# A change to a kernel

A Trainium2 kernel in raw Bass. Each change is traced through the code before it is run; then its result is given, and at the end why.

## The inputs

From the reference program:

~~~python
kernel_name = 'mk_gnn_preln_d2_gnn_r32_10fe89'
~~~

The reference program's inputs, by name, type and shape:

~~~text
x: float32 [50000, 128]
src: int32 [50000]
dst: int32 [50000]
edge_attr_64: float32 [50000, 64]
L0_gnn_Wq: float32 [128, 128]
L0_gnn_bq: float32 [128]
L0_gnn_Wk: float32 [128, 128]
L0_gnn_bk: float32 [128]
L0_gnn_Wv: float32 [128, 128]
L0_gnn_bv: float32 [128]
L0_gnn_Wskip: float32 [128, 128]
L0_gnn_bskip: float32 [128]
L1_gnn_W_kernel: float32 [128, 256]
L1_gnn_W_bias: float32 [256]
L1_gnn_We_kernel: float32 [64, 128]
L1_gnn_We_bias: float32 [128]
~~~

## The kernel

This version passes the check below. Parts that the changes do not touch are left out, as marked.

~~~python
from contextlib import ExitStack
import numpy as np
import concourse.bass as bass
from concourse import mybir
from concourse.alu_op_type import AluOpType as ALU
F32 = mybir.dt.float32
BF16 = mybir.dt.bfloat16
I32 = mybir.dt.int32
ACT = mybir.ActivationFunctionType
AX_X = mybir.AxisListType.X
N, D, E, HEADS, DE = 50000, 128, 50000, 4, 64
CH = D // HEADS
NODES = 100
TILES = N // NODES
WIN = 128
B = 10
BATCHES = TILES // B
PAIRS = B // 2
BH = B * HEADS
FIRST = PAIRS - 1
EPS = 1e-5
BIG = 3.0e38
SCALE = 1.0 / float(np.sqrt(CH))
ROWS = 125
EROWS = E // ROWS
TG = TILES // ROWS
RSQRT_BITS = float(0x5F3759DF)
NEWTON = 3
N_IDX, N_SEG, N_STAT, N_TILE, N_MID, N_FIN = 4, 3, 4 + 3 * NEWTON, 3 * PAIRS, 4, 4 * PAIRS
N_OUT = 3 * PAIRS
STAT_STEPS = N_STAT + 1
T_DVE = (STAT_STEPS + 8, STAT_STEPS + 6)
T_ACT = (3, 2)
T_PE = (2, 2)
C_DVE = (STAT_STEPS + 16, STAT_STEPS + 4)
C_ACT = (4, 2)
C_PE = (5, 2)
NEVER = 2.0 * TILES
class Batch:
    def __init__(self, off, i=None):
        self.off, self.i = off, i
    def plus(self, n):
        return Batch(self.off + n, self.i)
# ... lines 44 to 49 left out
    def count(self, per, n):
        return self.off * per + n if self.known else self.i * (2 * per) + (self.off * per + n)
    def half(self, per, n):
        return (self.off // 2) * per + n if self.known else self.i * per + ((self.off // 2) * per + n)
def wait(eng, sem, value):
    if isinstance(value, int) and value <= 0:
        return
    eng.wait_ge(sem, value)
def pairs_ahead(k, j):
    return k.plus(j // PAIRS), j % PAIRS
def exists(k):
    return not k.known or 0 <= k.off < BATCHES
def steps(eng, body, first, last):
    inner = first + 3
    rounds = (last - 2 - inner) // 2
    for n in range(first, inner):
        body(Batch(n))
    with eng.Fori(0, rounds) as i:
        for n in (inner, inner + 1):
            body(Batch(n, i))
    for n in range(inner + 2 * rounds, last + 1):
        body(Batch(n))
def build(nc, x, edges, ea, Wq, bq, Wk, bk, Wv, bv, Ws, bs, W1, b1, We, be, out):
    x1 = nc.dram_tensor("x1_rows", (N, D), F32, kind="Internal").ap()
    starts_dram = nc.dram_tensor("window_starts", (2 * TG, ROWS), I32, kind="Internal").ap()
    with ExitStack() as ctx:
        def sb(name, shape, dt=F32):
            return ctx.enter_context(nc.sbuf_tensor("sb_" + name, shape, dt))
        def bank(name):
            return ctx.enter_context(nc.psum_tensor("ps_" + name, [128, 512], F32))
        def sem(name):
            return ctx.enter_context(nc.semaphore(name))
# ... lines 82 to 87 left out
        w0 = sb("w0", [128, 4, D])
# ... lines 89 to 100 left out
        cmp1 = sb("cmp1", [ROWS, TG, EROWS])
# ... lines 102 to 115 left out
        unsorted = sb("unsorted", [1, 3])
        tile_no = sb("tile_no", [1, TILES])
        zeros = sb("zeros", [1, TILES])
        run_len = sb("run_len", [1, TILES])
        is_long = sb("is_long", [1, TILES])
        later = sb("later", [1, TILES])
        later_min = sb("later_min", [1, TILES])
        chunk_lo = sb("chunk_lo", [1, TILES])
        chunk_hi = sb("chunk_hi", [1, TILES])
        long_count_f = sb("long_count_f", [1, 1])
# ... lines 126 to 162 left out
        shift = sb("shift", [128, 2, 2 * B])
        hn = sb("hn", [NODES, 2, 2, D])
        hs = sb("hs", [128, 2, 2, D])
        hT = sb("hT", [128, 2, 2, 2, 128])
        qkv = sb("qkv", [128, 2, B, 3 * D])
        prod = sb("prod", [128, 2, D])
        alpha = sb("alpha", [128, 2, 128])
# ... lines 170 to 183 left out
        ps_hT, ps_qkv = banks[0:2], banks[2:4]
# ... lines 185 to 200 left out
        list_step = sem("list_step")
# ... lines 202 to 258 left out
        L0, L1 = Layer(0), Layer(1)
# ... lines 260 to 288 left out
        def _(sp):
# ... lines 290 to 316 left out
            def windows(k):
                p = k.par
                wait(sp, L0.idx, k.plus(-2).count(N_IDX, 2))
                sp.wait_ge(starts_in, 16)
                for t in range(B):
                    start = sp.value_load(starts[0:1, bass.ds(k.count(B, t), 1)], min_val=0, max_val=E - WIN)
                    sp.dma_start(rows_i[t:t + 1, p, :],
                                 edges[bass.ds(start, WIN), :].rearrange("(o e) two -> o (e two)", o=1)
                                 ).then_inc(L0.win[p], 16)
            def features(k):
                p = k.par
                wait(sp, L1.agg, k.plus(-2).count(B, B))
                sp.wait_ge(starts_in, 16)
                for t in range(B):
                    start = sp.value_load(starts[0:1, bass.ds(k.count(B, t), 1)], min_val=0, max_val=E - WIN)
                    sp.dma_start(eaw[:, p, t, 0:DE], ea[bass.ds(start, WIN), :]).then_inc(L1.ea[p], 16)
            def nodes(L, k, table, part):
                p = k.par
                first, last = ((0, 2 * FIRST), (2 * FIRST, B))[part]
                wait(sp, L.tile, k.plus(-2).count(N_TILE, 3 * last // 2))
                rows = table[bass.ds(k.count(B * NODES, first * NODES), (last - first) * NODES), :]
                sp.dma_start(xn[:, p, first:last, :], rows.rearrange("(t n) d -> n t d", n=NODES)
                             ).then_inc(L.xn[part][p], 16)
# ... lines 340 to 344 left out
            def step(L, table, to, done, per, k):
                if exists(k.plus(1)):
                    nodes(L, k.plus(1), table, 1)
                    if L is L1:
                        features(k.plus(1))
                if L is L0 and exists(k.plus(3)):
                    windows(k.plus(3))
                if exists(k.plus(2)):
                    nodes(L, k.plus(2), table, 0)
                if exists(k.plus(-1)):
                    store(L, k.plus(-1), to, done, per)
            windows(Batch(0))
            for part in (0, 1):
                nodes(L0, Batch(0), x, part)
            nodes(L0, Batch(1), x, 0)
            windows(Batch(1))
            windows(Batch(2))
            steps(sp, lambda k: step(L0, x, x1, L0.fin, N_FIN, k), 0, BATCHES)
            def long_rows(L, S, table):
                def before(i, tile, n):
                    sp.wait_ge(S.dve_tile, i * T_DVE[S.n])
                    sp.sem_inc(S.go, 1)
                    sp.dma_start(xn[:, 0, 0, :], table[bass.ds(tile * NODES, NODES), :]).then_inc(S.rows, 16)
                return before
# ... lines 369 to 445 left out
        def _(dve):
# ... lines 447 to 499 left out
            dve.wait_ge(bias_step, 3)
            dve.tensor_tensor(bres[:, 1, :], bres[:, 0, :], bpart[:, 1, :], ALU.subtract).then_inc(bias_step, 1)
            dve.wait_ge(bias_step, 4)
            dve.tensor_copy(bpart[:, 2, :], bres[:, 1, :]).then_inc(bias_step, 1)
# ... lines 504 to 506 left out
            def list_long_tiles():
                lo = starts[0:1, TILES:2 * TILES]
                hi = starts[0:1, TILES + 1:2 * TILES + 1]
                dve.wait_ge(starts_in, 16)
                dve.tensor_tensor(run_len[:], hi, starts[0:1, 0:TILES], ALU.subtract)
                dve.tensor_scalar(chunk_lo[:], lo, 1.0 / ROWS, -1.0, ALU.mult, ALU.add)
                dve.tensor_scalar(chunk_hi[:], hi, 1.0 / ROWS, 2.0, ALU.mult, ALU.add)
                dve.wait_ge(falls_summed, 1)
                dve.tensor_scalar(unsorted[:, 0:1], ps_mT[0:1, 0:1], 1.0, None, ALU.min).then_inc(list_step, 1)
                dve.wait_ge(list_step, 4)
                dve.tensor_scalar(unsorted[:, 1:2], unsorted[:, 0:1], -1.0, 1.0, ALU.mult, ALU.add)
                dve.tensor_scalar(unsorted[:, 2:3], unsorted[:, 0:1], float(EROWS), None, ALU.mult)
                dve.tensor_scalar(is_long[:], run_len[:], float(WIN), unsorted[:, 0:1], ALU.is_gt, ALU.max
                                  ).then_inc(list_step, 1)
                dve.wait_ge(list_step, 5)
                dve.tensor_scalar(first_chunk[:], chunk_lo[:], 0.0, unsorted[:, 1:2], ALU.max, ALU.mult)
                dve.tensor_scalar(end_chunk[:], chunk_hi[:], unsorted[:, 2:3], float(EROWS), ALU.max, ALU.min
                                  ).then_inc(list_step, 1)
                dve.tensor_reduce(long_count_f[:], is_long[:], AX_X, ALU.add).then_inc(list_step, 1)
                dve.tensor_scalar(later[:], is_long[:], -NEVER, NEVER, ALU.mult, ALU.add).then_inc(list_step, 1)
                dve.wait_ge(list_step, 8)
                dve.tensor_copy(long_count[:], long_count_f[:]).then_inc(list_step, 1)
                dve.tensor_tensor(later[:], later[:], tile_no[:], ALU.add).then_inc(list_step, 1)
                dve.wait_ge(list_step, 10)
                dve.tensor_tensor_scan(later_min[:, ::-1], zeros[:, ::-1], later[:, ::-1], 2 * NEVER,
                                       ALU.add, ALU.min).then_inc(list_step, 1)
                dve.wait_ge(list_step, 11)
                dve.tensor_scalar(next_long[:], later_min[:], float(TILES - 1), None, ALU.min).then_inc(list_step, 1)
            def idx_rows(k):
                p = k.par
                dve.wait_ge(L0.win[p], k.half(16 * B, 16 * B))
                wait(dve, L0.turned_idx, k.plus(-2).count(1, 1))
                wait(dve, L0.spread, k.plus(-2).count(1, 1))
                pairs = rows_i[:, p, :].rearrange("b (e two) -> b e two", two=2)
                dve.tensor_copy(rows_f[:, p, 0, :], pairs[:, :, 0]).then_inc(L0.idx, 1)
                dve.tensor_scalar(rows_f[:, p, 1, :], pairs[:, :, 1], n0tab[:, bass.ds(k.count(1, 0), 1)], None,
                                  ALU.subtract).then_inc(L0.idx, 1)
            def idx_cols(k):
                dve.wait_ge(L0.turned_idx, k.count(1, 1))
                cols = bass.ds(k.count(B, 0), B)
                dve.tensor_copy(src_all[:, cols], ps_misc[:, 0:B]).then_inc(L0.idx, 1)
                dve.tensor_copy(drel_all[:, cols], ps_misc[:, B:2 * B]).then_inc(L0.idx, 1)
            def gather_cols(L, k):
                dve.wait_ge(L0.idx, k.count(N_IDX, 3))
                wait(dve, L.gat[k.par], k.half(16 * B, 0))
                dve.tensor_scalar(src_idx[:, k.par, :], src_all[:, bass.ds(k.count(B, 0), B)], 0, None, ALU.add
                                  ).then_inc(L.cols, 1)
            def segment_mask(k):
                p = k.par
                dve.wait_ge(L0.spread, k.count(1, 1))
                wait(dve, L0.seg, k.plus(-1).count(N_SEG, N_SEG))
                dve.tensor_copy(drep[:], ps_misc[0:BH, 0:WIN]).then_inc(L0.seg, 1)
                dve.wait_ge(L0.seg, k.count(N_SEG, 1))
                dve.tensor_tensor(dne[:], drep[:, 1:WIN], drep[:, 0:WIN - 1], ALU.not_equal).then_inc(L0.seg, 1)
                dve.wait_ge(L0.seg, k.count(N_SEG, 2))
                dve.tensor_scalar(segm[:, p, 1:WIN], dne[:], -BIG, None, ALU.mult).then_inc(L0.seg, 1)
            def members(L, k, first, last, used):
                p, tiles = k.par, last - first
                dve.wait_ge(L0.idx, k.count(N_IDX, 4))
                wait(dve, L.agg, used)
                dve.tensor_tensor(member[:, p, first:last, :],
                                  drel_all[:, bass.ds(k.count(B, first), tiles)].unsqueeze(2)
                                  .to_broadcast([128, tiles, NODES]),
                                  iota[:].unsqueeze(1).to_broadcast([128, tiles, NODES]), ALU.is_equal
                                  ).then_inc(L.member, 1)
            def source_stats(L, k):
                p = k.par
                dve.wait_ge(L.gat[p], k.half(16 * B, 16 * B))
                wait(dve, L.stat, k.plus(-2).count(N_STAT, 1))
                for t in range(B):
                    ins = dve.bn_stats(st[:, p, B + t, :], xs[:, p, t, :])
                ins.then_inc(L.bn, 1)
            def node_stats(L, k, part):
                p = k.par
                first, last = ((0, 2 * FIRST), (2 * FIRST, B))[part]
                dve.wait_ge(L.xn[part][p], k.half(16, 16))
                if part == 0:
                    wait(dve, L.stat, k.plus(-2).count(N_STAT, 1))
                for t in range(first, last):
                    ins = dve.bn_stats(st[0:NODES, p, t, :], xn[:, p, t, :])
                if part == 1:
                    ins.then_inc(L.bn, 1)
# ... lines 589 to 612 left out
            def stat_step(L, k, n):
                if n == 0:
                    dve.wait_ge(L.bn, k.count(2, 2))
                    wait(dve, L.shift, k.plus(-1).count(1, 1))
                else:
                    dve.wait_ge(L.stat, k.count(N_STAT, n))
                if n == N_STAT - 1:
                    wait(dve, L.relu, k.plus(-2).count(2 * B, 2 * B))
                stat_math(n, k.par, slice(0, 2 * B)).then_inc(L.shift if n == N_STAT else L.stat, 1)
            def all_stats(L, k):
                source_stats(L, k)
                node_stats(L, k, 0)
                node_stats(L, k, 1)
                for n in range(N_STAT + 1):
                    stat_step(L, k, n)
# ... lines 628 to 636 left out
            def below_max(k):
                p = k.par
                dve.wait_ge(L0.maxT, k.count(1, 1))
                wait(dve, L0.exp, k.plus(-1).count(1, 1))
                dve.tensor_tensor(dl[:], alpha[:, p, 0:BH], ps_misc[:, 0:BH], ALU.subtract).then_inc(L0.mid, 1)
            def weigh(k):
                p = k.par
                dve.wait_ge(L0.exp, k.count(1, 1))
                wait(dve, L0.agg, k.plus(-2).count(PAIRS, PAIRS))
                split = dict(h=HEADS)
                dve.tensor_tensor(vw[:, p, :, 0:D].rearrange("e t (h c) -> e t h c", **split),
                                  qkv[:, p, :, 2 * D:3 * D].rearrange("e t (h c) -> e t h c", **split),
                                  vw[:, p, :, D:D + HEADS].unsqueeze(3).to_broadcast([128, B, HEADS, CH]),
                                  ALU.mult).then_inc(L0.mid, 1)
            def pair_scores(k, j):
                p = k.par
                dve.wait_ge(L0.dv, k.count(PAIRS, j + 1))
                dve.wait_ge(L0.qkv_sb, k.count(B, 2 * j + 2))
                wait(dve, L0.tile, k.count(N_TILE, 3 * j))
                t2 = slice(2 * j, 2 * j + 2)
                dve.tensor_tensor(prod[:], ps_dv[:, 2 * D:4 * D].rearrange("e (t c) -> e t c", t=2),
                                  qkv[:, p, t2, D:2 * D], ALU.mult).then_inc(L0.tile, 1)
                if j == 0:
                    wait(dve, L0.fin, k.plus(-2).count(N_FIN, N_FIN))
                dve.tensor_tensor(xsk[:, p, t2, :], xn[:, p, t2, :],
                                  ps_dv[0:NODES, 0:2 * D].rearrange("e (t c) -> e t c", t=2), ALU.add
                                  ).then_inc(L0.tile, 1)
                dve.wait_ge(L0.tile, k.count(N_TILE, 3 * j + 1))
                if j == 0:
                    wait(dve, L0.mid, k.plus(-2).count(N_MID, 3))
                dve.tensor_reduce(alpha[:, p, 2 * HEADS * j:2 * HEADS * (j + 1)],
                                  prod[:].rearrange("e t (h c) -> e (t h) c", h=HEADS), AX_X, ALU.add
                                  ).then_inc(L0.tile, 1)
            def out_step(k, j, n):
                p = k.par
                t2 = slice(2 * j, 2 * j + 2)
                a = ps_pair[j % 2][0:NODES, 0:2 * (D + 4)].rearrange("n (t c) -> n t c", t=2)
                if n == 0:
                    dve.wait_ge(L0.agg, k.count(PAIRS, j + 1))
                wait(dve, L0.fin, k.count(N_FIN, 4 * j + n))
                if n == 0:
                    dve.tensor_scalar(den[:], a[:, :, D:D + HEADS], 1e-16, None, ALU.add).then_inc(L0.fin, 1)
                elif n == 1:
                    dve.reciprocal(rden[:], den[:]).then_inc(L0.fin, 1)
                elif n == 2:
                    dve.tensor_tensor(att[:].rearrange("n t (h c) -> n t h c", h=HEADS),
                                      a[:, :, 0:D].rearrange("n t (h c) -> n t h c", h=HEADS),
                                      rden[:].unsqueeze(3).to_broadcast([NODES, 2, HEADS, CH]), ALU.mult
                                      ).then_inc(L0.fin, 1)
                else:
                    if j == 0:
                        wait(dve, L0.stored[p], k.half(16, 0))
                        dve.wait_ge(L0.tile, k.count(N_TILE, N_TILE))
                    dve.tensor_tensor(xo[:, p, t2, :], att[:], xsk[:, p, t2, :], ALU.add).then_inc(L0.fin, 1)
            def step0(k):
                this, prev, nxt, nxt2 = (exists(k.plus(n)) for n in (0, -1, 1, 2))
                def out_and_stats(j, first):
                    for n in range(4):
                        if prev:
                            out_step(k.plus(-1), j, n)
                        if nxt and first is not None and first + n <= N_STAT:
                            stat_step(L0, k.plus(1), first + n)
                if this:
                    segment_mask(k)
                if nxt2:
                    idx_rows(k.plus(2))
                if prev:
                    pair_scores(k.plus(-1), PAIRS - 1)
                if nxt2:
                    idx_cols(k.plus(2))
                    gather_cols(L0, k.plus(2))
                if nxt:
                    node_stats(L0, k.plus(1), 0)
                if prev:
                    segment_max(k.plus(-1))
                if nxt:
                    node_stats(L0, k.plus(1), 1)
                    stat_step(L0, k.plus(1), 0)
                if this:
                    pair_scores(k, 0)
                if nxt:
                    stat_step(L0, k.plus(1), 1)
                if prev:
                    below_max(k.plus(-1))
                if nxt:
                    for n in (2, 3):
                        stat_step(L0, k.plus(1), n)
                if prev:
                    weigh(k.plus(-1))
                if nxt:
                    stat_step(L0, k.plus(1), 4)
                if this:
                    pair_scores(k, 1)
                out_and_stats(0, 5)
                for n in range(9, STAT_STEPS):
                    if nxt:
                        stat_step(L0, k.plus(1), n)
                    if this and n == 10:
                        pair_scores(k, 2)
                out_and_stats(1, None)
                out_and_stats(2, None)
                if this:
                    pair_scores(k, 3)
                if nxt:
                    members(L0, k.plus(1), 0, 6, k.plus(-1).count(PAIRS, 3))
                out_and_stats(3, None)
                out_and_stats(4, None)
                if nxt:
                    members(L0, k.plus(1), 6, B, k.plus(-1).count(PAIRS, PAIRS))
                if nxt2:
                    source_stats(L0, k.plus(2))
            for n in range(2):
                idx_rows(Batch(n))
                idx_cols(Batch(n))
                gather_cols(L0, Batch(n))
            list_long_tiles()
            members(L0, Batch(0), 0, 6, 0)
            members(L0, Batch(0), 6, B, 0)
            all_stats(L0, Batch(0))
            source_stats(L0, Batch(1))
            steps(dve, step0, 0, BATCHES)
            def sum_step(k, j, n):
                p, q = k.par, (k.par * PAIRS + j) % 2
                t2 = slice(2 * j, 2 * j + 2)
                a = ps_self[q][0:NODES, 0:2 * D].rearrange("n (t c) -> n t c", t=2)
                m = ps_msg[q][0:NODES, 0:2 * (D + 4)].rearrange("n (t c) -> n t c", t=2)
                if n == 0:
                    dve.wait_ge(L1.qkv, k.count(B, 2 * j + 2))
                    wait(dve, L1.tile, k.count(N_OUT, 3 * j))
                    dve.tensor_tensor(yself[:], xn[:, p, t2, :], a, ALU.add).then_inc(L1.tile, 1)
                elif n == 1:
                    dve.tensor_scalar(deg[:], m[:, :, D:D + 1], 1.0, None, ALU.max).then_inc(L1.tile, 1)
                else:
                    dve.wait_ge(L1.tile, k.count(N_OUT, 3 * j + 2))
                    if j == 0:
                        wait(dve, L1.stored[p], k.half(16, 0))
                    for t in range(2):
                        ins = dve.scalar_tensor_tensor(xo[:, p, 2 * j + t, :], m[:, t, 0:D], deg[:, t, :],
                                                       yself[:, t, :], ALU.mult, ALU.add)
                    ins.then_inc(L1.tile, 1)
# ... lines 777 to 805 left out
                def before(i, tile, n):
                    base = i * T_DVE[S.n]
                    dve.wait_ge(S.rows, i * 16)
                    dve.bn_stats(st[0:NODES, 0, 0, :], xn[:, 0, 0, :]).then_inc(S.dve_tile, 1)
                    for m in range(STAT_STEPS):
                        dve.wait_ge(S.dve_tile, base + (1 + m))
                        stat_math(m, 0, slice(0, 1)).then_inc(S.dve_tile, 1)
                    dve.memset(acc[:], 0.0).then_inc(S.dve_tile, 1)
                    dve.memset(run_max[:], -BIG).then_inc(S.dve_tile, 1)
                    dve.wait_ge(S.pe_tile, i * T_PE[S.n] + 2)
                    if S is S0:
                        ins = dve.tensor_tensor(xsk[:, 0, 0, :], xn[:, 0, 0, :], ps_dv[0:NODES, 0:D], ALU.add)
                    else:
                        ins = dve.tensor_tensor(yself[:, 0, :], xn[:, 0, 0, :], ps_self[0][0:NODES, 0:D], ALU.add)
                    ins.then_inc(S.dve_tile, 1)
# ... lines 821 to 913 left out
        def _(act):
            def relu_pair(L, k, j, freed_sem, freed):
                p, q = k.par, (k.par * PAIRS + j) % 2
                if j == 0:
                    act.wait_ge(L.shift, k.count(1, 1))
                wait(act, freed_sem, freed)
                for t in range(2):
                    n = 2 * j + t
                    nc.scalar.activation(hn[:, q, t, :], xn[:, p, n, :], ACT.Relu,
                                         scale=rstd[0:NODES, p, n:n + 1], bias=shift[0:NODES, p, n:n + 1]
                                         ).then_inc(L.relu, 1)
                    nc.scalar.activation(hs[:, q, t, :], xs[:, p, n, :], ACT.Relu,
                                         scale=rstd[:, p, B + n:B + n + 1], bias=shift[:, p, B + n:B + n + 1]
                                         ).then_inc(L.relu, 1)
            def copy_hT(k, j):
                q = (k.par * PAIRS + j) % 2
                act.wait_ge(L0.hT, k.count(PAIRS, j + 1))
                wait(act, L0.dv, k.count(PAIRS, j - 1))
                src = ps_hT[q][:, :].rearrange("c (t s n) -> c t s n", t=2, s=2)
                nc.scalar.copy(hT[:, q, :, 0, 0:NODES], src[:, :, 0, 0:NODES])
                nc.scalar.copy(hT[:, q, :, 1, :], src[:, :, 1, :]).then_inc(L0.hT_sb, 1)
            def copy_qkv(k, j):
                p = k.par
                for t in range(2 * j, 2 * j + 2):
                    act.wait_ge(L0.qkv, k.count(B, t + 1))
                    if t == 0:
                        wait(act, L0.mid, k.plus(-2).count(N_MID, 4))
                    nc.scalar.copy(qkv[:, p, t, :], ps_qkv[t % 2][:, 0:3 * D]).then_inc(L0.qkv_sb, 1)
            def copy_memberT(k, g):
                t, n = 4 * g, min(4, B - 4 * g)
                act.wait_ge(L0.mT, k.count(3, g + 1))
                if g == 0:
                    wait(act, L0.dv, k.plus(-2).count(PAIRS, PAIRS))
                nc.scalar.copy(memberT[:, k.par, t:t + n, :],
                               ps_mT[0:NODES, 0:n * WIN].rearrange("n (t e) -> n t e", e=WIN)).then_inc(L0.mT_sb, 1)
            def exps(k):
                p = k.par
                act.wait_ge(L0.mid, k.count(N_MID, 3))
                wait(act, L0.agg, k.plus(-2).count(PAIRS, PAIRS))
                nc.scalar.activation(vw[:, p, :, D:D + HEADS], dl[:].rearrange("e (t h) -> e t h", h=HEADS),
                                     ACT.Exp, scale=SCALE).then_inc(L0.exp, 1)
            def step0(k):
                this, prev = exists(k), exists(k.plus(-1))
                for j in range(PAIRS):
                    ahead, a = pairs_ahead(k, j + 2)
                    if exists(ahead) and (this or a >= 2):
                        relu_pair(L0, ahead, a, L0.hT, ahead.count(PAIRS, a - 1))
                    ahead, a = pairs_ahead(k, j + 1)
                    if exists(ahead) and (this or a >= 1):
                        copy_hT(ahead, a)
                    if this and j == 0:
                        copy_memberT(k, 1)
                    if this:
                        copy_qkv(k, j)
                    if this and j == 0:
                        copy_memberT(k, 2)
                    if prev and j == 1:
                        exps(k.plus(-1))
                if exists(k.plus(1)):
                    copy_memberT(k.plus(1), 0)
# ... lines 974 to 995 left out
                def before(i, tile, n):
                    act.wait_ge(S.dve_tile, i * T_DVE[S.n] + (1 + STAT_STEPS))
                    nc.scalar.activation(hn[:, 0, 0, :], xn[:, 0, 0, :], ACT.Relu, scale=rstd[0:NODES, 0, 0:1],
                                         bias=shift[0:NODES, 0, 0:1]).then_inc(S.act_tile, 1)
                    act.wait_ge(S.pe_tile, i * T_PE[S.n] + 1)
                    nc.scalar.copy(hT[:, 0, 0, 0, 0:NODES], ps_hT[0][:, 0:NODES]).then_inc(S.act_tile, 1)
                    if S is S0:
                        act.wait_ge(S.pe_tile, i * T_PE[0] + 2)
                        nc.scalar.copy(qkv[0:NODES, 0, 0, 0:D], ps_qkv[0][0:NODES, 0:D]).then_inc(S.act_tile, 1)
# ... lines 1005 to 1034 left out
        def _(pe):
# ... lines 1036 to 1040 left out
            nc.tensor.transpose(ps_misc[0:2 * TG, 0:ROWS], st_f[:], ident[0:ROWS, 0:ROWS]).then_inc(starts_turned, 1)
            pe.wait_ge(list_step, 3)
            nc.tensor.matmul(ps_mT[0:1, 0:1], falls_any[:], ones[0:ROWS, 0:1], start=True, stop=True
                             ).then_inc(falls_summed, 1)
# ... lines 1045 to 1049 left out
            def turn_idx(k):
                p = k.par
                pe.wait_ge(L0.idx, k.count(N_IDX, 2))
                wait(pe, L0.idx, k.plus(-1).count(N_IDX, N_IDX))
                wait(pe, L0.seg, k.plus(-2).count(N_SEG, 1))
                wait(pe, L0.mid, k.plus(-4).count(N_MID, 3))
                pe.sem_inc(L0.small_turn, 1)
                nc.tensor.transpose(ps_misc[:, 0:B], rows_f[:, p, 0, :], ident[0:B, 0:B])
                nc.tensor.transpose(ps_misc[:, B:2 * B], rows_f[:, p, 1, :], ident[0:B, 0:B]
                                    ).then_inc(L0.turned_idx, 1)
            def spread_rows(k):
                wait(pe, L0.fin, k.plus(-2).count(N_FIN, 4 * 3 + 3))
                wait(pe, L0.mid, k.plus(-2).count(N_MID, 3))
                pe.wait_ge(L0.idx, k.plus(1).count(N_IDX, N_IDX) if exists(k.plus(1)) else
                           k.count(N_IDX, N_IDX))
                nc.tensor.matmul(ps_misc[0:BH, 0:WIN], rep[:], rows_f[:, k.par, 1, :], start=True, stop=True
                                 ).then_inc(L0.spread, 1)
            def turn_members(k, g):
                p, t = k.par, 4 * g
                if g < 2:
                    pe.wait_ge(L0.member, k.count(2, g + 1))
                wait(pe, L0.mT_sb, k.count(3, g))
                for n in range(min(4, B - t)):
                    last = nc.tensor.transpose(ps_mT[0:NODES, n * WIN:(n + 1) * WIN], member[:, p, t + n, :], ident[:])
                last.then_inc(L0.mT, 1)
            def turn_h(k, j):
                q = (k.par * PAIRS + j) % 2
                pe.wait_ge(L0.relu, k.count(2 * B, 4 * j + 4))
                wait(pe, L0.hT_sb, k.count(PAIRS, j - 1))
                out4 = ps_hT[q][:, :].rearrange("c (t s n) -> c t s n", t=2, s=2)
                for t in range(2):
                    nc.tensor.transpose(out4[:, t, 0, 0:NODES], hn[:, q, t, :], ident[0:NODES, 0:NODES])
                    last = nc.tensor.transpose(out4[:, t, 1, :], hs[:, q, t, :], ident[:])
                last.then_inc(L0.hT, 1)
            def project(k, j):
                q = (k.par * PAIRS + j) % 2
                pe.wait_ge(L0.hT_sb, k.count(PAIRS, j + 1))
                for t in range(2):
                    n = 2 * j + t
                    wait(pe, L0.qkv_sb, k.count(B, n - 1))
                    nc.tensor.matmul(ps_qkv[n % 2][:, 0:D], hT[:, q, t, 0, :], w0[:, 0, :], start=True, stop=False)
                    nc.tensor.matmul(ps_qkv[n % 2][:, 0:D], ones_b[:], bsplit[:, 0:D], start=False, stop=True)
                    kv = ps_qkv[n % 2][:, D:3 * D]
                    nc.tensor.matmul(kv, hT[:, q, t, 1, :], w0[:, 1:3, :].rearrange("c j n -> c (j n)"),
                                     start=True, stop=False)
                    nc.tensor.matmul(kv, ones_b[:], bsplit[:, D:3 * D], start=False, stop=True
                                     ).then_inc(L0.qkv, 1)
            def skip_and_qe(k, j):
                p, q = k.par, (k.par * PAIRS + j) % 2
                pe.wait_ge(L0.qkv_sb, k.count(B, 2 * j + 2))
                if j == 0:
                    pe.wait_ge(L0.mT_sb, k.count(3, 3))
                    wait(pe, L0.tile, k.plus(-1).count(N_TILE, N_TILE))
                else:
                    pe.wait_ge(L0.tile, k.count(N_TILE, 3 * j - 1))
                for t in range(2):
                    sk = ps_dv[:, t * D:(t + 1) * D]
                    nc.tensor.matmul(sk, hT[:, q, t, 0, :], w0[:, 3, :], start=True, stop=False)
                    nc.tensor.matmul(sk, ones_b[:], bsplit[:, 3 * D:4 * D], start=False, stop=True)
                for t in range(2):
                    last = nc.tensor.matmul(ps_dv[:, (2 + t) * D:(3 + t) * D], memberT[:, p, 2 * j + t, :],
                                            qkv[0:NODES, p, 2 * j + t, 0:D], start=True, stop=True)
                last.then_inc(L0.dv, 1)
            def turn_alpha(k):
                if not exists(k.plus(1)):
                    wait(pe, L0.fin, k.plus(-1).count(N_FIN, 4 * 3 + 3))
                pe.wait_ge(L0.tile, k.count(N_TILE, N_TILE))
                pe.wait_ge(L0.seg, k.plus(1).count(N_SEG, 1) if exists(k.plus(1)) else
                           k.count(N_SEG, 1))
                if exists(k.plus(3)):
                    pe.wait_ge(L0.idx, k.plus(3).count(N_IDX, N_IDX))
                nc.tensor.transpose(ps_misc[:, 0:WIN], alpha[:, k.par, :], ident[:]).then_inc(L0.aT, 1)
            def turn_max(k):
                pe.wait_ge(L0.mid, k.count(N_MID, 2))
                pe.sem_inc(L0.small_turn, 1)
                nc.tensor.transpose(ps_misc[:, 0:BH], smax[:], ident[0:BH, 0:BH]).then_inc(L0.maxT, 1)
            def aggregate(k, j):
                p = k.par
                pe.wait_ge(L0.mid, k.count(N_MID, 4))
                wait(pe, L0.fin, k.count(N_FIN, 4 * j - 5 if j > 1 else -1))
                for t in range(2):
                    last = nc.tensor.matmul(ps_pair[j % 2][0:NODES, t * (D + 4):(t + 1) * (D + 4)],
                                            member[:, p, 2 * j + t, :], vw[:, p, 2 * j + t, :],
                                            start=True, stop=True)
                last.then_inc(L0.agg, 1)
            def step0(k):
                this, prev = exists(k), exists(k.plus(-1))
                if this:
                    spread_rows(k)
                for j in range(PAIRS):
                    behind, a = pairs_ahead(k, j - 1)
                    if exists(behind) and (this or j == 0):
                        skip_and_qe(behind, a)
                    if this and j == 0 and exists(k.plus(2)):
                        turn_idx(k.plus(2))
                    ahead, a = pairs_ahead(k, j + 1)
                    if this and exists(ahead):
                        turn_h(ahead, a)
                    if this and j == 0:
                        turn_members(k, 1)
                    if this:
                        project(k, j)
                    if this and j == 0:
                        turn_members(k, 2)
                    if prev:
                        if j == 0:
                            turn_alpha(k.plus(-1))
                        if j == 1:
                            turn_max(k.plus(-1))
                        for n in ((), (), (0,), (1, 2), (3, 4))[j]:
                            aggregate(k.plus(-1), n)
                if exists(k.plus(1)):
                    turn_members(k.plus(1), 0)
            for n in range(2):
                turn_idx(Batch(n))
            turn_h(Batch(0), 0)
            turn_members(Batch(0), 0)
            steps(pe, step0, 0, BATCHES)
            def turn_and_sum(k, t):
                p, q = k.par, (k.par * PAIRS + t // 2) % 2
                pe.wait_ge(L1.relu, k.count(2 * B, 2 * t + 2))
                if t == 0:
                    pe.wait_ge(L1.member, k.count(1, 1))
                    pe.wait_ge(L1.ea[p], k.half(16 * B, 16 * B))
                wait(pe, L1.hT_sb, k.count(B, t - 1))
                ps = ps_t1[t % 2]
                nc.tensor.transpose(ps[:, 0:NODES], hn[:, q, t % 2, :], ident[0:NODES, 0:NODES])
# ... lines 1177 to 1198 left out
                def before(i, tile, n):
                    pe.wait_ge(S.act_tile, i * T_ACT[S.n] + 1)
                    nc.tensor.transpose(ps_hT[0][:, 0:NODES], hn[:, 0, 0, :], ident[0:NODES, 0:NODES]
                                        ).then_inc(S.pe_tile, 1)
                    pe.wait_ge(S.act_tile, i * T_ACT[S.n] + 2)
                    rows = hT[:, 0, 0, 0, 0:NODES]
                    if S is S0:
                        targets = ((ps_qkv[0], w0[:, 0, :], 0), (ps_dv, w0[:, 3, :], 3 * D))
                    else:
                        targets = ((ps_self[0], w1[:, 0:D], 4 * D),)
                    for to, w, b in targets:
                        nc.tensor.matmul(to[0:NODES, 0:D], rows, w, start=True, stop=False)
                        last = nc.tensor.matmul(to[0:NODES, 0:D], ones_b[:, 0:NODES], bsplit[:, b:b + D],
                                                start=False, stop=True)
                    last.then_inc(S.pe_tile, 1)
# ... lines 1214 to 1255 left out
_ORDER = ["x", "edges", "edge_attr_64", "L0_gnn_Wq", "L0_gnn_bq", "L0_gnn_Wk", "L0_gnn_bk", "L0_gnn_Wv", "L0_gnn_bv",
          "L0_gnn_Wskip", "L0_gnn_bskip", "L1_gnn_W_kernel", "L1_gnn_W_bias", "L1_gnn_We_kernel", "L1_gnn_We_bias"]
def kernel(**inputs):
# ... lines 1259 to 1264 left out
    args = [nc.dram_tensor(n, a.shape, mybir.dt.from_np(a.dtype), kind="ExternalInput").ap() for n, a in ins.items()]
    out = nc.dram_tensor("out_rows", (N, D), F32, kind="ExternalOutput").ap()
# ... lines 1267 to 1270 left out
~~~

## The check

Each version is built for the chip and then run in the instruction-level simulator with its race detector on. The run must end, and the outputs must be finite and agree with the reference within bounds. A version can fail by a data race, a semaphore race, a deadlock, NaN or inf, wrong values, a read of memory that it has not written, or a refusal by the build. The simulator fills memory that was never written with NaN and refuses most reads of bytes that still belong to an earlier tile.

## Change 1, to the kernel above

~~~diff
--- before.py
+++ after.py
@@ -116,9 +116,8 @@
         unsorted = sb("unsorted", [1, 3])
         tile_no = sb("tile_no", [1, TILES])
         zeros = sb("zeros", [1, TILES])
-        run_len = sb("run_len", [1, TILES])
-        is_long = sb("is_long", [1, TILES])
-        later = sb("later", [1, TILES])
+        cmp1_row = cmp1[0:1, :, :].rearrange("o g r -> o (g r)")
+        run_len, is_long, later = (cmp1_row[:, n * TILES:(n + 1) * TILES] for n in range(3))
         later_min = sb("later_min", [1, TILES])
         chunk_lo = sb("chunk_lo", [1, TILES])
         chunk_hi = sb("chunk_hi", [1, TILES])
@@ -163,7 +162,7 @@
         shift = sb("shift", [128, 2, 2 * B])
         hn = sb("hn", [NODES, 2, 2, D])
         hs = sb("hs", [128, 2, 2, D])
-        hT = sb("hT", [128, 2, 2, 2, 128])
+        hT = sb("hT", [128, PAIRS, 2, 2, 128])
         qkv = sb("qkv", [128, 2, B, 3 * D])
         prod = sb("prod", [128, 2, D])
         alpha = sb("alpha", [128, 2, 128])
@@ -347,8 +346,8 @@
                     nodes(L, k.plus(1), table, 1)
                     if L is L1:
                         features(k.plus(1))
-                if L is L0 and exists(k.plus(3)):
-                    windows(k.plus(3))
+                if L is L0 and exists(k.plus(4)):
+                    windows(k.plus(4))
                 if exists(k.plus(2)):
                     nodes(L, k.plus(2), table, 0)
                 if exists(k.plus(-1)):
@@ -356,9 +355,10 @@
             windows(Batch(0))
             for part in (0, 1):
                 nodes(L0, Batch(0), x, part)
+            windows(Batch(1))
             nodes(L0, Batch(1), x, 0)
-            windows(Batch(1))
             windows(Batch(2))
+            windows(Batch(3))
             steps(sp, lambda k: step(L0, x, x1, L0.fin, N_FIN, k), 0, BATCHES)
             def long_rows(L, S, table):
                 def before(i, tile, n):
@@ -508,7 +508,7 @@
                 lo = starts[0:1, TILES:2 * TILES]
                 hi = starts[0:1, TILES + 1:2 * TILES + 1]
                 dve.wait_ge(starts_in, 16)
-                dve.tensor_tensor(run_len[:], hi, starts[0:1, 0:TILES], ALU.subtract)
+                dve.tensor_tensor(run_len, hi, starts[0:1, 0:TILES], ALU.subtract)
                 dve.tensor_scalar(chunk_lo[:], lo, 1.0 / ROWS, -1.0, ALU.mult, ALU.add)
                 dve.tensor_scalar(chunk_hi[:], hi, 1.0 / ROWS, 2.0, ALU.mult, ALU.add)
                 dve.wait_ge(falls_summed, 1)
@@ -516,17 +516,17 @@
                 dve.wait_ge(list_step, 4)
                 dve.tensor_scalar(unsorted[:, 1:2], unsorted[:, 0:1], -1.0, 1.0, ALU.mult, ALU.add)
                 dve.tensor_scalar(unsorted[:, 2:3], unsorted[:, 0:1], float(EROWS), None, ALU.mult)
-                dve.tensor_scalar(is_long[:], run_len[:], float(WIN), unsorted[:, 0:1], ALU.is_gt, ALU.max
+                dve.tensor_scalar(is_long, run_len, float(WIN), unsorted[:, 0:1], ALU.is_gt, ALU.max
                                   ).then_inc(list_step, 1)
                 dve.wait_ge(list_step, 5)
                 dve.tensor_scalar(first_chunk[:], chunk_lo[:], 0.0, unsorted[:, 1:2], ALU.max, ALU.mult)
                 dve.tensor_scalar(end_chunk[:], chunk_hi[:], unsorted[:, 2:3], float(EROWS), ALU.max, ALU.min
                                   ).then_inc(list_step, 1)
-                dve.tensor_reduce(long_count_f[:], is_long[:], AX_X, ALU.add).then_inc(list_step, 1)
-                dve.tensor_scalar(later[:], is_long[:], -NEVER, NEVER, ALU.mult, ALU.add).then_inc(list_step, 1)
+                dve.tensor_reduce(long_count_f[:], is_long, AX_X, ALU.add).then_inc(list_step, 1)
+                dve.tensor_scalar(later, is_long, -NEVER, NEVER, ALU.mult, ALU.add).then_inc(list_step, 1)
                 dve.wait_ge(list_step, 8)
                 dve.tensor_copy(long_count[:], long_count_f[:]).then_inc(list_step, 1)
-                dve.tensor_tensor(later[:], later[:], tile_no[:], ALU.add).then_inc(list_step, 1)
+                dve.tensor_tensor(later, later, tile_no[:], ALU.add).then_inc(list_step, 1)
                 dve.wait_ge(list_step, 10)
                 dve.tensor_tensor_scan(later_min[:, ::-1], zeros[:, ::-1], later[:, ::-1], 2 * NEVER,
                                        ALU.add, ALU.min).then_inc(list_step, 1)
@@ -689,22 +689,15 @@
                         dve.wait_ge(L0.tile, k.count(N_TILE, N_TILE))
                     dve.tensor_tensor(xo[:, p, t2, :], att[:], xsk[:, p, t2, :], ALU.add).then_inc(L0.fin, 1)
             def step0(k):
-                this, prev, nxt, nxt2 = (exists(k.plus(n)) for n in (0, -1, 1, 2))
+                this, prev, nxt, nxt2, nxt3 = (exists(k.plus(n)) for n in (0, -1, 1, 2, 3))
                 def out_and_stats(j, first):
                     for n in range(4):
                         if prev:
                             out_step(k.plus(-1), j, n)
                         if nxt and first is not None and first + n <= N_STAT:
                             stat_step(L0, k.plus(1), first + n)
-                if this:
-                    segment_mask(k)
-                if nxt2:
-                    idx_rows(k.plus(2))
                 if prev:
                     pair_scores(k.plus(-1), PAIRS - 1)
-                if nxt2:
-                    idx_cols(k.plus(2))
-                    gather_cols(L0, k.plus(2))
                 if nxt:
                     node_stats(L0, k.plus(1), 0)
                 if prev:
@@ -715,30 +708,36 @@
                 if this:
                     pair_scores(k, 0)
                 if nxt:
-                    stat_step(L0, k.plus(1), 1)
+                    for n in (1, 2, 3):
+                        stat_step(L0, k.plus(1), n)
                 if prev:
                     below_max(k.plus(-1))
                 if nxt:
-                    for n in (2, 3):
+                    for n in (4, 5, 6, 7):
                         stat_step(L0, k.plus(1), n)
                 if prev:
                     weigh(k.plus(-1))
                 if nxt:
-                    stat_step(L0, k.plus(1), 4)
+                    for n in (8, 9):
+                        stat_step(L0, k.plus(1), n)
                 if this:
                     pair_scores(k, 1)
-                out_and_stats(0, 5)
-                for n in range(9, STAT_STEPS):
-                    if nxt:
-                        stat_step(L0, k.plus(1), n)
-                    if this and n == 10:
-                        pair_scores(k, 2)
+                out_and_stats(0, 10)
+                if nxt:
+                    segment_mask(k.plus(1))
+                if nxt3:
+                    idx_rows(k.plus(3))
+                if this:
+                    pair_scores(k, 2)
+                if nxt3:
+                    idx_cols(k.plus(3))
+                    gather_cols(L0, k.plus(3))
                 out_and_stats(1, None)
                 out_and_stats(2, None)
+                if nxt:
+                    members(L0, k.plus(1), 0, 6, k.plus(-1).count(PAIRS, 3))
                 if this:
                     pair_scores(k, 3)
-                if nxt:
-                    members(L0, k.plus(1), 0, 6, k.plus(-1).count(PAIRS, 3))
                 out_and_stats(3, None)
                 out_and_stats(4, None)
                 if nxt:
@@ -749,10 +748,14 @@
                 idx_rows(Batch(n))
                 idx_cols(Batch(n))
                 gather_cols(L0, Batch(n))
+            segment_mask(Batch(0))
+            idx_rows(Batch(2))
+            idx_cols(Batch(2))
             list_long_tiles()
             members(L0, Batch(0), 0, 6, 0)
             members(L0, Batch(0), 6, B, 0)
             all_stats(L0, Batch(0))
+            gather_cols(L0, Batch(2))
             source_stats(L0, Batch(1))
             steps(dve, step0, 0, BATCHES)
             def sum_step(k, j, n):
@@ -928,10 +931,10 @@
             def copy_hT(k, j):
                 q = (k.par * PAIRS + j) % 2
                 act.wait_ge(L0.hT, k.count(PAIRS, j + 1))
-                wait(act, L0.dv, k.count(PAIRS, j - 1))
+                wait(act, L0.dv, k.plus(-1).count(PAIRS, j + 1))
                 src = ps_hT[q][:, :].rearrange("c (t s n) -> c t s n", t=2, s=2)
-                nc.scalar.copy(hT[:, q, :, 0, 0:NODES], src[:, :, 0, 0:NODES])
-                nc.scalar.copy(hT[:, q, :, 1, :], src[:, :, 1, :]).then_inc(L0.hT_sb, 1)
+                nc.scalar.copy(hT[:, j, :, 0, 0:NODES], src[:, :, 0, 0:NODES])
+                nc.scalar.copy(hT[:, j, :, 1, :], src[:, :, 1, :]).then_inc(L0.hT_sb, 1)
             def copy_qkv(k, j):
                 p = k.par
                 for t in range(2 * j, 2 * j + 2):
@@ -955,14 +958,14 @@
             def step0(k):
                 this, prev = exists(k), exists(k.plus(-1))
                 for j in range(PAIRS):
-                    ahead, a = pairs_ahead(k, j + 2)
-                    if exists(ahead) and (this or a >= 2):
-                        relu_pair(L0, ahead, a, L0.hT, ahead.count(PAIRS, a - 1))
                     ahead, a = pairs_ahead(k, j + 1)
                     if exists(ahead) and (this or a >= 1):
                         copy_hT(ahead, a)
                     if this and j == 0:
                         copy_memberT(k, 1)
+                    ahead, a = pairs_ahead(k, j + 2)
+                    if exists(ahead) and (this or a >= 2):
+                        relu_pair(L0, ahead, a, L0.hT, ahead.count(PAIRS, a - 1))
                     if this:
                         copy_qkv(k, j)
                     if this and j == 0:
@@ -1050,18 +1053,17 @@
             def turn_idx(k):
                 p = k.par
                 pe.wait_ge(L0.idx, k.count(N_IDX, 2))
-                wait(pe, L0.idx, k.plus(-1).count(N_IDX, N_IDX))
+                if k.known and k.off < 3:
+                    wait(pe, L0.idx, k.plus(-1).count(N_IDX, N_IDX))
                 wait(pe, L0.seg, k.plus(-2).count(N_SEG, 1))
-                wait(pe, L0.mid, k.plus(-4).count(N_MID, 3))
                 pe.sem_inc(L0.small_turn, 1)
                 nc.tensor.transpose(ps_misc[:, 0:B], rows_f[:, p, 0, :], ident[0:B, 0:B])
                 nc.tensor.transpose(ps_misc[:, B:2 * B], rows_f[:, p, 1, :], ident[0:B, 0:B]
                                     ).then_inc(L0.turned_idx, 1)
             def spread_rows(k):
-                wait(pe, L0.fin, k.plus(-2).count(N_FIN, 4 * 3 + 3))
                 wait(pe, L0.mid, k.plus(-2).count(N_MID, 3))
-                pe.wait_ge(L0.idx, k.plus(1).count(N_IDX, N_IDX) if exists(k.plus(1)) else
-                           k.count(N_IDX, N_IDX))
+                if k.known and k.off < 2:
+                    pe.wait_ge(L0.idx, k.plus(1).count(N_IDX, N_IDX))
                 nc.tensor.matmul(ps_misc[0:BH, 0:WIN], rep[:], rows_f[:, k.par, 1, :], start=True, stop=True
                                  ).then_inc(L0.spread, 1)
             def turn_members(k, g):
@@ -1082,20 +1084,19 @@
                     last = nc.tensor.transpose(out4[:, t, 1, :], hs[:, q, t, :], ident[:])
                 last.then_inc(L0.hT, 1)
             def project(k, j):
-                q = (k.par * PAIRS + j) % 2
                 pe.wait_ge(L0.hT_sb, k.count(PAIRS, j + 1))
                 for t in range(2):
                     n = 2 * j + t
                     wait(pe, L0.qkv_sb, k.count(B, n - 1))
-                    nc.tensor.matmul(ps_qkv[n % 2][:, 0:D], hT[:, q, t, 0, :], w0[:, 0, :], start=True, stop=False)
+                    nc.tensor.matmul(ps_qkv[n % 2][:, 0:D], hT[:, j, t, 0, :], w0[:, 0, :], start=True, stop=False)
                     nc.tensor.matmul(ps_qkv[n % 2][:, 0:D], ones_b[:], bsplit[:, 0:D], start=False, stop=True)
                     kv = ps_qkv[n % 2][:, D:3 * D]
-                    nc.tensor.matmul(kv, hT[:, q, t, 1, :], w0[:, 1:3, :].rearrange("c j n -> c (j n)"),
+                    nc.tensor.matmul(kv, hT[:, j, t, 1, :], w0[:, 1:3, :].rearrange("c j n -> c (j n)"),
                                      start=True, stop=False)
                     nc.tensor.matmul(kv, ones_b[:], bsplit[:, D:3 * D], start=False, stop=True
                                      ).then_inc(L0.qkv, 1)
             def skip_and_qe(k, j):
-                p, q = k.par, (k.par * PAIRS + j) % 2
+                p = k.par
                 pe.wait_ge(L0.qkv_sb, k.count(B, 2 * j + 2))
                 if j == 0:
                     pe.wait_ge(L0.mT_sb, k.count(3, 3))
@@ -1104,20 +1105,19 @@
                     pe.wait_ge(L0.tile, k.count(N_TILE, 3 * j - 1))
                 for t in range(2):
                     sk = ps_dv[:, t * D:(t + 1) * D]
-                    nc.tensor.matmul(sk, hT[:, q, t, 0, :], w0[:, 3, :], start=True, stop=False)
+                    nc.tensor.matmul(sk, hT[:, j, t, 0, :], w0[:, 3, :], start=True, stop=False)
                     nc.tensor.matmul(sk, ones_b[:], bsplit[:, 3 * D:4 * D], start=False, stop=True)
                 for t in range(2):
                     last = nc.tensor.matmul(ps_dv[:, (2 + t) * D:(3 + t) * D], memberT[:, p, 2 * j + t, :],
                                             qkv[0:NODES, p, 2 * j + t, 0:D], start=True, stop=True)
                 last.then_inc(L0.dv, 1)
             def turn_alpha(k):
+                wait(pe, L0.fin, k.plus(-1).count(N_FIN, 4 * 3 + 3))
+                pe.wait_ge(L0.tile, k.count(N_TILE, N_TILE))
+                if k.known and k.off == 0:
+                    pe.wait_ge(L0.idx, k.plus(3).count(N_IDX, N_IDX))
                 if not exists(k.plus(1)):
-                    wait(pe, L0.fin, k.plus(-1).count(N_FIN, 4 * 3 + 3))
-                pe.wait_ge(L0.tile, k.count(N_TILE, N_TILE))
-                pe.wait_ge(L0.seg, k.plus(1).count(N_SEG, 1) if exists(k.plus(1)) else
-                           k.count(N_SEG, 1))
-                if exists(k.plus(3)):
-                    pe.wait_ge(L0.idx, k.plus(3).count(N_IDX, N_IDX))
+                    wait(pe, L0.seg, k.count(N_SEG, 1))
                 nc.tensor.transpose(ps_misc[:, 0:WIN], alpha[:, k.par, :], ident[:]).then_inc(L0.aT, 1)
             def turn_max(k):
                 pe.wait_ge(L0.mid, k.count(N_MID, 2))
@@ -1126,6 +1126,10 @@
             def aggregate(k, j):
                 p = k.par
                 pe.wait_ge(L0.mid, k.count(N_MID, 4))
+                if j == 1 and exists(k.plus(4)):
+                    pe.wait_ge(L0.idx, k.plus(4).count(N_IDX, N_IDX))
+                elif j == 1 and exists(k.plus(2)):
+                    pe.wait_ge(L0.seg, k.plus(2).count(N_SEG, 1))
                 wait(pe, L0.fin, k.count(N_FIN, 4 * j - 5 if j > 1 else -1))
                 for t in range(2):
                     last = nc.tensor.matmul(ps_pair[j % 2][0:NODES, t * (D + 4):(t + 1) * (D + 4)],
@@ -1134,34 +1138,36 @@
                 last.then_inc(L0.agg, 1)
             def step0(k):
                 this, prev = exists(k), exists(k.plus(-1))
-                if this:
-                    spread_rows(k)
                 for j in range(PAIRS):
-                    behind, a = pairs_ahead(k, j - 1)
-                    if exists(behind) and (this or j == 0):
-                        skip_and_qe(behind, a)
-                    if this and j == 0 and exists(k.plus(2)):
-                        turn_idx(k.plus(2))
                     ahead, a = pairs_ahead(k, j + 1)
                     if this and exists(ahead):
                         turn_h(ahead, a)
                     if this and j == 0:
                         turn_members(k, 1)
+                    if prev:
+                        for n in ((), (), (0,), (1, 2), (3, 4))[j]:
+                            aggregate(k.plus(-1), n)
+                    behind, a = pairs_ahead(k, j - 1)
+                    if exists(behind) and (this or j == 0):
+                        skip_and_qe(behind, a)
+                    if j == 2 and exists(k.plus(1)):
+                        spread_rows(k.plus(1))
                     if this:
                         project(k, j)
                     if this and j == 0:
                         turn_members(k, 2)
-                    if prev:
-                        if j == 0:
-                            turn_alpha(k.plus(-1))
-                        if j == 1:
-                            turn_max(k.plus(-1))
-                        for n in ((), (), (0,), (1, 2), (3, 4))[j]:
-                            aggregate(k.plus(-1), n)
+                    if j == 2 and exists(k.plus(3)):
+                        turn_idx(k.plus(3))
+                    if prev and j == 0:
+                        turn_alpha(k.plus(-1))
+                    if prev and j == 1:
+                        turn_max(k.plus(-1))
                 if exists(k.plus(1)):
                     turn_members(k.plus(1), 0)
             for n in range(2):
                 turn_idx(Batch(n))
+            spread_rows(Batch(0))
+            turn_idx(Batch(2))
             turn_h(Batch(0), 0)
             turn_members(Batch(0), 0)
             steps(pe, step0, 0, BATCHES)
~~~

### Trace

1. The diff, hunk by hunk.
- `run_len`, `is_long` and `later` become views of `cmp1` partition 0; the `list_long_tiles` operands follow.
- `hT` goes from 2 slots to `PAIRS` slots.
- SP: `windows` runs 4 batches ahead; the prologue adds `windows(Batch(3))`.
- DVE `step0`: `segment_mask` moves to k+1, and `idx_rows`/`idx_cols`/`gather_cols` to k+3. They now sit around `pair_scores(k, 2)`. Stat steps and `members` shift.
- DVE prologue: adds `segment_mask(0)`, `idx_rows(2)`, `idx_cols(2)` and `gather_cols(2)`.
- ACT: `copy_hT` indexes `hT` by j and waits `L0.dv` one batch back; `relu_pair` moves after `copy_hT`.
- PE: `turn_idx`, `spread_rows` and `turn_alpha` change waits on `idx`, `seg`, `mid`, `fin`. `project` and `skip_and_qe` index `hT` by j. `aggregate(k, 1)` gains a wait on `L0.idx` or `L0.seg`. PE `step0` puts `aggregate` ahead of `skip_and_qe`, and `spread_rows(k+1)`, `turn_idx(k+3)` at j=2. The prologue adds `spread_rows(0)` and `turn_idx(2)`.

2. Views in `cmp1`. TG = 500/125 = 4 and EROWS = 400, so a row holds 1600 fp32; three views need 1500 and stay in bounds. All three are written in `list_long_tiles` before they are read: `run_len` first, `is_long` after list_step 4, `later` after that. `later[:, ::-1]` is a view of a view, with the same element step as before. The code that fills and reads `cmp1` earlier is not fully printed. The first write follows `dve.wait_ge(starts_in, 16)`, and starts are what that comparison produces; other uses of `cmp1` cannot be judged here.

3. Space. `hT` grows by 3·2·2·128... per slot 2·2·128·4 = 2048 bytes, so 6144 bytes. The three removed tensors give back 3·2000 = 6000 bytes. Net of the tensor sizes is +144 bytes per partition. The total cannot be formed from the printed lines.

4. `hT` slots. Does `copy_hT(1, 0)` overwrite slot 0 while the PE still reads it? It waits `k.plus(-1).count(PAIRS, j + 1)` = dv ≥ 1, incremented by the last matmul of `skip_and_qe(0, 0)`. `project(0, 0)` precedes it on the PE, and the Trainium skill's page on TensorE states that matmuls complete in program order. The slot is free.

5. Prologue counts, N_IDX = 4.
- DVE `idx_rows(0)`, `idx_cols(0)`, `idx_rows(1)`, `idx_cols(1)` bring idx to 8. PE `spread_rows(0)` waits idx ≥ 8, giving spread 1.
- `segment_mask(0)` gives seg 1 with its first instruction. `idx_rows(2)` needs win[0] ≥ 320, turned_idx ≥ 1, spread ≥ 1; SP's `windows(2)` needs idx ≥ 2. All are met; idx becomes 10.
- PE `turn_idx(2)` waits idx ≥ 10, idx ≥ 8, seg ≥ 1, and gives turned_idx 3. `idx_cols(2)` brings idx to 12.
- `gather_cols(2)` waits `gat[0]` ≥ 160; the gathers are left out, so that side is taken as supplied.

6. Step 0, where `prev` is false. PE j=0 runs `turn_h`, `turn_members` and `project(0, 0)`; j=1 runs `skip_and_qe(0, 0)`, dv 1; j=2 runs `skip_and_qe(0, 1)`, dv 2, then `spread_rows(1)`, which needs idx ≥ 12 and has it. It then reaches `turn_idx(3)`, which needs idx ≥ 14 and seg ≥ 4. DVE passes `pair_scores(0, 1)` with dv ≥ 2, runs `segment_mask(1)` (seg 4) and `idx_rows(3)` (idx 14, spread ≥ 2 held). So `turn_idx(3)` proceeds. DVE then waits in `pair_scores(0, 2)` for dv ≥ 3; PE j=3 has no aggregate in this step and issues `skip_and_qe(0, 2)`. DVE goes on to `idx_cols(3)`, idx 16. Step 0 completes.

7. Step 1, PE side up to j=2. j=0: `skip_and_qe(0, 4)` makes dv 5; `turn_alpha(0)` needs idx ≥ 16, held, and tile ≥ 15 from `pair_scores(0, 4)`. j=1: `skip_and_qe(1, 0)`, dv 6; `turn_max(0)`. j=2: `aggregate(0, 0)` needs mid ≥ 4 from `weigh(0)`, which DVE issues before `pair_scores(1, 1)`, so it is reachable; `skip_and_qe(1, 1)` makes dv 7; `spread_rows(2)` needs mid ≥ 3; `turn_idx(4)` needs idx ≥ 18, from `idx_rows(4)`, and seg ≥ 7, from `segment_mask(2)`. Both stand before `pair_scores(k, 2)` on DVE, so this also passes.

8. Step 1, PE j=3. Does the new wait in `aggregate` depend on work the PE has not yet issued? The order in the new loop is `turn_h(1, 4)`, then `for n in (1, 2)`: `aggregate(0, n)`, and only then `skip_and_qe(behind, a)` with `pairs_ahead(k, 2)` = (batch 1, pair 2). `aggregate(0, 1)` meets `if j == 1 and exists(k.plus(4)): pe.wait_ge(L0.idx, k.plus(4).count(N_IDX, N_IDX))`, which is idx ≥ 4·4+4 = 20.

9. Who brings idx to 20? `idx_rows(4)` takes it from 16 to 18. The last two come from `idx_cols(4)`. In DVE `step0` the printed order is `idx_rows(k.plus(3))`, `pair_scores(k, 2)`, `idx_cols(k.plus(3))`. `pair_scores(1, 2)` begins with `dve.wait_ge(L0.dv, k.count(PAIRS, j + 1))`, that is dv ≥ 5+3 = 8.

10. dv stands at 7 (step 7). The eighth increment is the last matmul of `skip_and_qe(1, 2)`, placed behind `aggregate(0, 1)` in the PE stream. The PE thus waits for idx 20 with idx at 18, and DVE waits for dv 8 with dv at 7. No other printed line increments `L0.dv` or `L0.idx`. Only LDWEIGHTS can be pulled ahead on TensorE, and it raises no semaphore, so no reordering breaks the cycle.

11. Could another engine release it? ACT only supplies `hT_sb`, `qkv_sb`, `relu` and `exp`; SP only `win` and `xn`. Neither touches dv or idx. In the old order, `skip_and_qe(k, 2)` came at the head of j=3 and `aggregate` had no idx wait, so the cycle is new.

12. Remaining places, briefly. `ps_misc` ordering in step 1 holds: `spread_rows(2)` waits on `below_max(0)` through mid ≥ 3, and `turn_idx(4)` waits on the first instruction of `segment_mask(2)`, the one that reads `ps_misc`. `segm` has slots by parity; `segment_mask(2)` follows `segment_max(0)` on the same DVE queue, and `below_max(0)` between them waits on `L0.maxT`, which PE raises after its wait for mid ≥ 2. Whether the gathers use `small_turn` is left out.

13. Weighing. Nothing printed fails before step 1. The cycle between `aggregate(0, 1)` and `pair_scores(1, 2)` is met on every schedule, at the second trip of the layer-0 loop. The forecast is a hang.

Verdict before the run: it deadlocks (chance of passing: 3 in 100).

### Result

The version deadlocked.

~~~text
DeadlockException: Deadlock detected!
simulate(): machine quiescent with 15 timeline(s) still parked — deadlock:
  Core 0: PE waits for DVE, DVE waits for PE.
  The program has branches, so an instruction said to be still to come may never run.
  Core 0: PE is stuck at I-9241 (Matmult, kernel.py:1135): L0_idx_step (Sem129) is 18 and must be >= 20. DVE I-4514 (TensorCopy, kernel.py:547) would add 1, but comes 4 instructions after I-4508, where DVE is stuck; 13 more instructions would add to it.
  Core 0: DVE is stuck at I-4508 (EventSemaphore, just before kernel.py:657): L0_skip_and_qe_ready (Sem147) is 7 and must be >= 8. PE I-9254 (Matmult, kernel.py:1111) would add 1, but comes 11 instructions after I-9241, where PE is stuck; 32 more instructions would add to it.
  Core 0: ACT is stuck at I-7630 (TensorCopy, kernel.py:944): L0_qkv_ready (Sem145) is 16 and must be >= 17. PE I-9260 (Matmult, kernel.py:1096) would add 1, but comes 16 instructions after I-9241, where PE is stuck; 63 more instructions would add to it.
  Core 0: PL is stuck at I-3400 (RegisterAlu, just before kernel.py:428): L0_gather_cols_ready (Sem132) is 4 and must be
~~~

## Trying a fix

Steps 8 to 10 found it: PE at I-9241 needs L0_idx_step 20, DVE at I-4508 needs skip_and_qe_ready 8. `idx_cols` must precede `pair_scores(k, 2)`; `aggregate` keeps its guard. Separately, looped step 46 issues `windows(50)`, a batch past the end; SP needs a longer tail.

~~~diff
--- before.py
+++ after.py
@@ -60,7 +60,7 @@
 def exists(k):
     return not k.known or 0 <= k.off < BATCHES
-def steps(eng, body, first, last):
+def steps(eng, body, first, last, tail=2):
     inner = first + 3
-    rounds = (last - 2 - inner) // 2
+    rounds = (last - tail - inner) // 2
     for n in range(first, inner):
         body(Batch(n))
@@ -360,5 +360,5 @@
             windows(Batch(2))
             windows(Batch(3))
-            steps(sp, lambda k: step(L0, x, x1, L0.fin, N_FIN, k), 0, BATCHES)
+            steps(sp, lambda k: step(L0, x, x1, L0.fin, N_FIN, k), 0, BATCHES, 4)
             def long_rows(L, S, table):
                 def before(i, tile, n):
@@ -728,9 +728,8 @@
                 if nxt3:
                     idx_rows(k.plus(3))
+                    idx_cols(k.plus(3))
+                    gather_cols(L0, k.plus(3))
                 if this:
                     pair_scores(k, 2)
-                if nxt3:
-                    idx_cols(k.plus(3))
-                    gather_cols(L0, k.plus(3))
                 out_and_stats(1, None)
                 out_and_stats(2, None)
~~~

`turn_idx(k+3)` precedes `aggregate(k-1, 1)` on PE and needs only `segment_mask(k+1)` and `idx_rows(k+3)`, so `idx_cols` can finish, then the aggregate and `skip_and_qe(k, 2)`. `gather_cols(k+3)` waits on gathers that `source_stats(k+1)` already awaited. SP now loops through step 44, so the last window batch is 49. The left-out gather code, and races that the hang hid, remain the risk; a pass is more likely than not. Chance of passing: 72 in 100.

The patched version passed the check.

The run confirms that the cycle is gone; the patched version was not run on a chip. The patch cures it and keeps the guard in `aggregate`. It gives up `pair_scores(k, 2)` between `idx_rows` and `idx_cols`; moving `gather_cols` too is more than the cycle needs. On PE, `skip_and_qe` could instead go ahead of `aggregate`, which would also break this cycle; that order was not run. The longer SP tail was not tested alone, so neither its need nor harm from `windows(50)` is proven.

## Why change 1 failed

The deciding rule comes from the code: two in-order streams deadlock when each waits on an increment that stands later in the other and nothing else supplies either increment. Before the change, `aggregate` had no wait on `L0.idx` and `skip_and_qe` stood before it on PE. A chip would hang too: the Trainium skill's hang page lists unsatisfiable semaphore waits as a cause, and its TensorE page has matmuls complete in program order.

The trace in hindsight. The forecast of a deadlock was right, and steps 8 to 10 decided it. Step 11 is false in two places: "ACT only supplies `hT_sb`, `qkv_sb`, `relu` and `exp`" omits `L0.mT_sb`, which `copy_memberT` increments, and `S.act_tile`; "SP only `win` and `xn`" omits `L1.ea`, `S.go` and `S.rows`. None of these is idx or dv. Steps 5 and 12 rest on the left-out gathers and `segment_max`. The trace missed the last rolled trip: `rounds` = (50-2-3)//2 = 22, so the loop runs steps 3 to 46 and `windows(k.plus(4))` reaches batch 50, though the batches end at 49. In the patched version SP has (50-4-3)//2 = 21 rounds, which end at step 44 with window batch 48; step 45, outside the loop, issues batch 49. What batch 50 would do was not shown by a run. The result confirms step 7, that PE gets past j=2 of step 1.

To carry over. When a wait is added to one engine's stream, or blocks are reordered around a wait on either engine, list what the awaited increment stands behind on the other engine, and check that nothing there waits for work that is issued after the wait. When a loop body looks further ahead, recount the last rolled trip too.
